# A change to a kernel

A Trainium2 kernel in raw Bass. Each change is traced through the code before it is run; then its result is given, and at the end why.

## The inputs

From the reference program:

~~~python
kernel_name = 'mk_gnn_preln_d2_gnn_r8_3f8e70'
~~~

The reference program's inputs, by name, type and shape:

~~~text
x: float32 [12500, 64]
src: int32 [212500]
dst: int32 [212500]
edge_attr_64: float32 [212500, 64]
L0_gnn_Wl: float32 [3, 64, 64]
L0_gnn_Wr: float32 [3, 64, 64]
L0_gnn_b: float32 [3, 64]
L1_gnn_W0: float32 [128, 64]
L1_gnn_b0: float32 [64]
L1_gnn_W1: float32 [64, 64]
L1_gnn_b1: float32 [64]
L1_gnn_W2: float32 [64, 64]
L1_gnn_b2: float32 [64]
~~~

## The kernel

This version passes the check below. Parts that the changes do not touch are left out, as marked.

~~~python
from contextlib import ExitStack
import concourse.bass as bass
from concourse import mybir
F32 = mybir.dt.float32
F16 = mybir.dt.float16
# ... lines 6 to 11 stand in the diff
N = 12500
E = 212500
D = 64
LAYERS = 3
EPS = 1e-5
GP = 125
GT = N // GP
GE = E // GP
P = 128
LO = 125
HI = N // LO
G = 5
# ... lines 24 to 43 stand in the diff
SPAN = 152
DMA_P = 112
assert LO * SR * NS == E and GROUPS * G * NB == N and ROW * ROWS == E
def dense_path(nc, x, src, dst, attr, Wl, Wr, b, W0, b0, W1, b1, W2, b2, out, verdict, used, kept):
    with ExitStack() as ctx:
        def sb(name, shape, dt=F32, stack=ctx):
            return stack.enter_context(nc.sbuf_tensor(name, shape, dt))
        def pb(name, shape, dt=F32, stack=ctx):
            return stack.enter_context(nc.psum_tensor(name, shape, dt))
        def sem(name, stack=ctx):
            used.append(stack.enter_context(nc.semaphore(name)))
# ... lines 55 to 61 stand in the diff
        low = sb("low", [P, GROUPS * NB], F16)
        col = sb("col", [P, GROUPS * NB], F16)
        rel = sb("rel", [LO, NS * SR], F16)
        base_i = sb("base_i", [1, NS], I32)
        ident = sb("ident", [P, P])
        wl = sb("wl", [P, LAYERS, D])
        wr = sb("wr", [D + 1, LAYERS, D])
        w0a = sb("w0a", [P, D])
        w0v = sb("w0v", [D, D])
        w1 = sb("w1", [D, D])
        w2 = sb("w2", [D, D])
# ... lines 73 to 79 stand in the diff
        constants = sem("constants")
        sp_turns, act_turns, pe_turns, pool_turns = sem("sp_turns"), sem("act_turns"), sem("pe_turns"), sem("pool_turns")
        def by_tile(a):
            return a.rearrange("(h p) d -> p h d", p=LO)
        with ExitStack() as part:
            def psb(name, shape, dt=F32):
                return sb("p_" + name, shape, dt, part)
            X = psb("X", [LO, HI, D])
            Y = psb("Y", [LO, HI, D])
            stat = psb("stat", [LO, 3, HI])
            heads_i = psb("heads_i", [1, ROWS], I32)
            heads_f = psb("heads_f", [1, ROWS])
            heads = psb("heads", [GROUPS, ROWS])
            ones = psb("ones", [1, P])
            limit_i = psb("limit_i", [GROUPS, NB], I32)
# ... lines 95 to 112 left out
            def ps(name):
                return sem("p_" + name, part)
# ... lines 115 to 128 left out
            def _(sp):
# ... lines 130 to 135 left out
                sp.dma_start(wl[0:D, :, :], Wl.rearrange("l i o -> i l o")).then_inc(ld_w, 16)
                sp.dma_start(wl[D:P, :, :], Wl.rearrange("l i o -> i l o")).then_inc(ld_w, 16)
# ... lines 138 to 140 left out
                sp.dma_start(w0a[D:P, :], W0[0:D, :]).then_inc(ld_w, 16)
# ... lines 142 to 152 left out
                sp.dma_start(rcnt_d.rearrange("o (b g f) -> (o g) b f", g=GROUPS, f=G), cnt[:, :, :]).then_inc(cnt_stored, 16)
# ... lines 154 to 158 left out
            def _(pool):
                nc.gpsimd.memset(ones[:, :], 1.0).then_inc(constants, 1)
                nc.gpsimd.iota(limit_i[:, :], pattern=[[BLOCK, NB]], base=0, channel_multiplier=G).then_inc(limits_ok, 1)
                nc.gpsimd.memset(ident[:, :], 0.0).then_inc(pool_step, 1)
                nc.gpsimd.memset(flags[:, :], 0.0).then_inc(constants, 1)
                pool.wait_ge(pool_step, 1)
                nc.gpsimd.affine_select(out=ident[:, :], in_=ident[:, :], compare_op=ALU.not_equal, fill=1.0,
                                        base=0, pattern=[[-1, P]], channel_multiplier=1).then_inc(constants, 1)
                pool.wait_ge(row_ok, 1)
                for t in range(NB):
                    if t >= 4:
                        pool.wait_ge(row_used, t - 3)
                    nc.gpsimd.indirect_dma_start(
                        out=rows[:, t % 4, :], out_offset=None, in_=dst.rearrange("(r c) -> r c", c=ROW),
                        in_offset=bass.IndirectOffsetOnAxis(ap=row_i[:, t:t + 1], axis=0)).then_inc(row_in[t % 4], 16)
                pool.wait_ge(begin_ok, 1)
                for list_, to, win_in in ((dst, wd, dst_in), (src, ws, src_in)):
                    for t in range(NB):
                        nc.gpsimd.indirect_dma_start(
                            out=to[:, t, :], out_offset=None, in_=list_.unsqueeze(1),
                            in_offset=bass.IndirectOffsetOnAxis(ap=begin_i[:, t:t + 1], axis=0)).then_inc(win_in, 16)
# ... lines 180 to 182 left out
            def _(pe):
                pe.wait_ge(constants, 3)
                pe.wait_ge(heads_f_ok, 1)
                nc.tensor.matmul(ps_S[0][0:GROUPS, 0:ROWS], ones[:, 0:GROUPS], heads_f[:, :], start=True, stop=True).then_inc(heads_ps, 1)
                pe.wait_ge(base_f_ok, 1)
                nc.tensor.matmul(ps_mix[0:LO, 0:NS], ones[:, 0:LO], base_f[:, :], start=True, stop=True).then_inc(base_ps, 1)
                pe.wait_ge(normed, 1)
                for t in range(NB):
                    if t >= 2:
                        pe.wait_ge(h_copied, t - 1)
                    for k in range(SUBS):
                        last = nc.tensor.transpose(ps_build[t % 2][0:D, 0, LO * k:LO * (k + 1)], Y[:, SUBS * t + k, :], ident[0:LO, 0:LO])
                    last.then_inc(h_turned, 1)
                pe.wait_ge(c_ok, 1)
                for t in range(NB):
# ... lines 198 to 200 left out
                    nc.tensor.transpose(ps_S[t % 2][:, 256:256 + GROUPS], hi_f[:, t, :], ident[0:GROUPS, 0:GROUPS]).then_inc(idx_turned, 1)
            @block.scalar
            def _(act):
# ... lines 204 to 208 left out
                nc.scalar.activation(H[0][:, :, 0:D], Y[:, :, :], ACT.Copy).then_inc(act_step, 1)
                act.wait_ge(act_step, 1)
                nc.scalar.activation(X[:, :, :], H[0][:, :, 0:D], ACT.Copy, scale=LOW_SCALE).then_inc(halved, 1)
                for t in range(NB):
# ... lines 213 to 215 left out
                    nc.scalar.copy(hT_sb[:, t % 2, :], ps_build[t % 2][0:D, 0, 0:BLOCK]).then_inc(h_copied, 1)
                for t in range(NB):
                    act.wait_ge(idx_turned, t + 1)
                    nc.scalar.copy(low[:, GROUPS * t:GROUPS * (t + 1)], ps_S[t % 2][:, 0:GROUPS])
                    nc.scalar.copy(col[:, GROUPS * t:GROUPS * (t + 1)], ps_S[t % 2][:, 256:256 + GROUPS]).then_inc(idx_copied, 1)
            @block.vector
            def _(dve):
                count = [0]
                def step(ins):
                    count[0] += 1
                    ins.then_inc(dve_step, 1)
                    dve.wait_ge(dve_step, count[0])
# ... lines 228 to 251 left out
                step(nc.vector.scalar_tensor_tensor(begin_f[:, :], row_f[:, :], float(ROW), begin_f[:, :], ALU.mult, ALU.add))
                step(nc.vector.tensor_scalar(begin_f[:, :], begin_f[:, :], float(E - P), None, ALU.min))
# ... lines 254 to 259 left out
                v = stat[:, 1, :]
                step(nc.vector.tensor_reduce(v, X[:, :, :], AX.X, ALU.add))
                nc.vector.tensor_scalar(v, v, 1.0 / D, EPS, ALU.mult, ALU.add).then_inc(varied, 1)
                dve.wait_ge(rooted, 1)
                step(nc.vector.reciprocal(v, v))
                step(nc.vector.tensor_tensor(Y[:, :, :], Y[:, :, :], v.unsqueeze(2).broadcast_to((LO, HI, D)), ALU.mult))
                nc.vector.tensor_scalar(Y[:, :, :], Y[:, :, :], 0.0, None, ALU.max).then_inc(normed, 1)
# ... lines 267 to 273 stand in the diff
                step(nc.vector.tensor_copy(rel3, rel_i[:, :, :]))
                dve.wait_ge(base_ps, 1)
                step(nc.vector.tensor_tensor(rel3, rel3, ps_mix[0:LO, 0:NS].unsqueeze(2).broadcast_to((LO, NS, SR)), ALU.subtract))
                in_span = Y2[:, 0:NS * SR]
                nc.vector.tensor_copy(rel[:, :], rel_f)
                step(nc.vector.tensor_scalar(in_span, rel_f, 0.0, None, ALU.is_ge))
                step(nc.vector.scalar_tensor_tensor(in_span, rel_f, SPAN - 0.5, in_span, ALU.is_lt, ALU.mult))
                step(nc.vector.tensor_reduce(flags[0:LO, 1:2], in_span, AX.X, ALU.add))
                dve.wait_ge(dst_in, 16 * NB)
                step(nc.vector.tensor_copy(off[:, :, :], wd[:, :, :]))
                step(nc.vector.tensor_tensor(off[:, :, :], off[:, :, :], limit[:, :].unsqueeze(2).broadcast_to((GROUPS, NB, P)), ALU.subtract))
                step(nc.vector.tensor_scalar(ok[:, :, :], off[:, :, :], 0.0, None, ALU.is_ge))
                step(nc.vector.scalar_tensor_tensor(ok[:, :, :], off[:, :, :], G - 0.5, ok[:, :, :], ALU.is_lt, ALU.mult))
# ... lines 287 to 289 left out
                step(nc.vector.tensor_scalar(hi_f[:, :, :], lo_f[:, :, :], -float(LO // 2), 1.0 / LO, ALU.add, ALU.mult))
                step(nc.vector.tensor_scalar(hi_f[:, :, :], hi_f[:, :, :], magic, None, ALU.add))
                step(nc.vector.tensor_scalar(hi_f[:, :, :], hi_f[:, :, :], magic, None, ALU.subtract))
                step(nc.vector.scalar_tensor_tensor(lo_f[:, :, :], hi_f[:, :, :], -float(LO), lo_f[:, :, :], ALU.mult, ALU.add))
                step(nc.vector.scalar_tensor_tensor(hi_f[:, :, :], hi_f[:, :, :], float(G), off[:, :, :], ALU.mult, ALU.add))
                step(nc.vector.scalar_tensor_tensor(hi_f[:, :, :], hi_f[:, :, :], 1.0, ok[:, :, :], ALU.add, ALU.mult))
                nc.vector.tensor_scalar(hi_f[:, :, :], hi_f[:, :, :], -1.0, None, ALU.add).then_inc(c_ok, 1)
                for f in range(G):
                    step(nc.vector.tensor_scalar(ok[:, :, :], off[:, :, :], float(f), None, ALU.is_equal))
                    step(nc.vector.tensor_reduce(cnt[:, :, f], ok[:, :, :], AX.X, ALU.add))
# ... lines 300 to 308 stand in the diff
        hT_out = sb("hT_out", [D, BLOCK])
        scaled = [sb(f"scaled{i}", [P, BLOCK]) for i in range(2)]
        halves = sb("halves", [LO, SUBS, 2 * D], F16)
        big = sb("big", [LO, SUBS, D])
# ... lines 313 to 320 stand in the diff
                eng.wait_ge(s_, v_)
            eng.sem_inc(turns, 1)
        class Node:
            def __init__(self, layer, stack):
                def s(name):
                    return sem(f"{name}{layer}", stack)
                self.summed = [s("summed_a"), s("summed_b")]
                self.scaled = [s("scaled_a"), s("scaled_b")]
# ... lines 329 to 337 left out
        def node_pe_mix(pe, nd, l, j):
            hold(pe, pe_turns, nd.scaled[0], j + 1, (nd.scaled[1], j + 1), (nd.hT_in, 16 * j + 16))
            for k in range(SUBS):
                to, at = ps_mix[0:LO, D * k:D * (k + 1)], slice(LO * k, LO * (k + 1))
                nc.tensor.matmul(to, scaled[0][:, at], wl[:, l, :], start=True, stop=False)
                nc.tensor.matmul(to, scaled[1][:, at], wl[:, l, :], start=False, stop=False)
                last = nc.tensor.matmul(to, hT_in[:, at], wr[:, l, :], start=False, stop=True)
            last.then_inc(nd.mixed, 1)
        def node_pe_turn(pe, nd, j):
            hold(pe, pe_turns, nd.acted, j + 1)
            for k in range(SUBS):
                last = nc.tensor.transpose(ps_turn[0:D, LO * k:LO * (k + 1)], h_rows[:, k, :], ident[0:LO, 0:LO])
            last.then_inc(nd.turned, 1)
        def node_dve_scale(dve, nd, half, j):
            dve.wait_ge(nd.in_, 16 * j + 16)
            dve.wait_ge(nd.summed[half], j + 1)
            nc.vector.tensor_tensor(scaled[half][:, :], ps_S[half][:, 0:BLOCK], rcb[:, :], ALU.mult).then_inc(nd.scaled[half], 1)
        def node_dve_low(dve, nd, j):
            dve.wait_ge(nd.acted, j + 1)
            dve.wait_ge(nd.big, j + 1)
            nc.vector.scalar_tensor_tensor(halves[:, :, D:2 * D], h_rows[:, :, :], LOW_SCALE, big[:, :, :],
                                           ALU.mult, ALU.subtract).then_inc(nd.step, 1)
            nc.vector.tensor_reduce(top[:, 0:1], h_rows[:, :, :], AX.XY, ALU.max).then_inc(nd.step, 1)
            dve.wait_ge(nd.step, 2 * j + 2)
            nc.vector.tensor_tensor(flags[0:LO, 3:4], flags[0:LO, 3:4], top[:, 0:1], ALU.max).then_inc(nd.low, 1)
        def node_act_relu(act, nd, j):
# ... lines 364 to 366 left out
            nc.scalar.activation(halves[:, :, 0:D], mixed, ACT.Relu).then_inc(nd.high, 1)
# ... lines 368 to 372 left out
        def node_pool(pool, nd, l, j):
            hold(pool, pool_turns, nd.high, j + 1)
            nc.gpsimd.tensor_scalar(big[:, :, :], halves[:, :, 0:D], LOW_SCALE, None, ALU.mult).then_inc(nd.big, 1)
            hold(pool, pool_turns, nd.low, j + 1)
            nc.gpsimd.tensor_copy(H[(l + 1) % 2][:, bass.ds(SUBS * j, SUBS), :], halves[:, :, :]).then_inc(nd.placed, 1)
        def node_sp_load(sp, nd, l, j, first=False):
            if not first:
                hold(sp, sp_turns, nd.scaled[0], j, (nd.scaled[1], j), (nd.mixed, j))
            sp.dma_start(rcb[:, :], rcnt_d[0:1, bass.ds(BLOCK * j, BLOCK)].broadcast_to((P, BLOCK))).then_inc(nd.in_, 16)
            sp.dma_start(hT_in[0:D, :], h_T[l][:, bass.ds(BLOCK * j, BLOCK)]).then_inc(nd.hT_in, 16)
        def node_sp_store(sp, nd, l, j):
            hold(sp, sp_turns, nd.copied, j + 1)
            sp.dma_start(h_T[l + 1][:, bass.ds(BLOCK * j, BLOCK)], hT_out[:, :]).then_inc(nd.stored, 16)
# ... lines 386 to 404 stand in the diff
                body(1, 1)
                with eng.Fori(1, (NB - 1) // 2) as m:
                    body(m * 2, 0)
                    body(m * 2 + 1, 1)
                for i in range(NB - 1, NB + 2):
                    body(i, i % 2)
            def does(i, lag):
                return 0 <= i - lag < NB if isinstance(i, int) else True
            @block.sync
            def _(sp):
                def body(i, par):
# ... lines 416 to 424 stand in the diff
                turns(sp, body)
                sp.wait_ge(a_stored[0], 16 * CHUNKS * ((NB + 1) // 2))
                sp.wait_ge(a_stored[1], 16 * CHUNKS * (NB // 2))
                sp.wait_ge(nd.summed[1], NB)
                sp.wait_ge(rows_ok, NB)
                for c in range(CHUNKS):
                    load_chunk(sp, 1, 0, c)
                sp.wait_ge(nd.stored, 16 * NB)
            @block.gpsimd
# ... lines 434 to 454 stand in the diff
            def _(pe):
                pe.wait_ge(iota_ok, 4)
                def body(i, par):
                    for k in range(UNITS):
                        if does(i, 0):
                            slot = k % OH_SLOTS
                            pe.wait_ge(onehots, i * UNITS + k + 1)
                            if slot == POOL_SLOT:
# ... lines 463 to 488 stand in the diff
            def _(act):
                def body(i, par):
                    for k in range(UNITS):
                        if does(i, 0):
                            more = []
                            if k == 0 and not (isinstance(i, int) and i < 2):
                                more = [(nd.summed[1], i - 1)]
# ... lines 496 to 507 stand in the diff
            def _(dve):
                nc.vector.memset(hT_in[D:D + 1, :], 1.0).then_inc(iota_ok, 1)
# ... lines 510 to 539 stand in the diff
                nc.vector.tensor_reduce(flags[:, 2:3], rowmax[:, :], AX.X, ALU.max).then_inc(rows_ok, 1)
        def layer(l):
            last_layer = l == LAYERS - 1
            with ExitStack() as part:
                def ls(name):
                    return sem(f"l{l}_{name}", part)
                def lsb(name, shape, dt=F32):
                    return sb(f"l{l}_{name}", shape, dt, part)
                loaded = chunk_in[l - 1]
                nd = Node(l, part)
                consumed = [ls(f"consumed{c}") for c in range(CHUNKS - 1)] + [nd.summed[1]]
                if last_layer:
                    x_in = lsb("x_in", [LO, SUBS, D])
                    x1 = lsb("x1", [LO, SUBS, D])
# ... lines 554 to 557 left out
                    result = lsb("result", [LO, SUBS, D])
                    st = lsb("st", [LO, 3, SUBS])
                    h2T = lsb("h2T", [D, BLOCK])
                    y0 = lsb("y0", [D, BLOCK])
                    y1 = lsb("y1", [D, BLOCK])
                    x_ok, aggd, x1_ok, centred, squared, varied, rooted, normed, turned2, h2_ok = (
                        pool_dma_sem("l2_x_ok"), ls("aggd"), ls("x1_ok"), ls("centred"), ls("squared"), ls("varied"), ls("rooted"),
                        ls("normed"), ls("turned2"), ls("h2_ok"))
                    p0, y0_ok, p1, y1_ok, p2, x1b_ok, out_ok, out_stored, out_free, step = (
                        ls("p0"), ls("y0_ok"), ls("p1"), ls("y1_ok"), ls("p2"), ls("x1b_ok"), ls("out_ok"),
                        pool_dma_sem("l2_out_stored"), ls("out_free"), ls("step"))
                else:
                    iota_s = lsb("iota_s", [P, SPAN], F16)
                    edges = lsb("edges", [LO, 2, SR, D])
# ... lines 572 to 578 stand in the diff
                SE = A1S[:, :]
                node_rows = "(b k p) d -> b p k d"
                block = part.enter_context(nc.Block())
                def turns(eng, body):
                    body(0)
                    with eng.Fori(1, NB - 1) as b_:
                        body(b_)
                    body(NB - 1)
                    body(NB)
                def multiplies(t):
                    return not (isinstance(t, int) and t == NB)
                def is_last(t):
                    return isinstance(t, int) and t == NB - 1
# ... lines 592 to 604 left out
                def _(pool):
                    if not last_layer:
                        nc.gpsimd.memset(A1S[:, :], 0.0).then_inc(zeroed, 1)
# ... lines 608 to 613 left out
                    def body(t):
                        if multiplies(t):
# ... lines 616 to 618 left out
                            pool.dma_start(rcb[:, :], rcnt_d[0:1, bass.ds(t * BLOCK, BLOCK)].broadcast_to((P, BLOCK))).then_inc(nd.in_, 16)
                            pool.dma_start(hT_in[0:D, :], h_T[l][:, bass.ds(t * BLOCK, BLOCK)]).then_inc(nd.hT_in, 16)
# ... lines 621 to 625 left out
                        if has_node(t) and not last_layer:
                            node_pool(pool, nd, l, t - 1)
                            hold(pool, pool_turns, nd.copied, t)
                            pool.dma_start(h_T[l + 1][:, bass.ds((t - 1) * BLOCK, BLOCK)], hT_out[:, :]).then_inc(nd.stored, 16)
                            hold(pool, nd.free, nd.stored, t * 16)
                        if has_node(t) and last_layer:
                            hold(pool, pool_turns, x1_ok, t)
                            nc.gpsimd.tensor_tensor(x1b[:, :, :], x1[:, :, :], b2_bc[:, :, :], ALU.add).then_inc(x1b_ok, 1)
# ... lines 634 to 642 left out
                def superchunk(pe, t, k):
                    slot = k % 2
                    waits = [(esplit, t * SC + k + 1)]
                    if not (isinstance(t, int) and t == 0 and k < 2):
                        waits.append((eadded, t * SC + k - 1))
                    hold(pe, pe_turns, hot, t * SC + k + 1, *waits)
                    for r in range(SR):
                        last = nc.tensor.matmul(ps_build[slot][:, 0, 0:SPAN], edge_halves[:, slot, r, :], onehot[:, slot, r, :],
                                                start=r == 0, stop=r == SR - 1)
                    last.then_inc(esummed, 1)
                @block.tensor
                def _(pe):
                    def body(t):
                        for h in range(HI):
                            half, c = h // (HI // 2), h // CHUNK
                            if multiplies(t):
                                if h % (HI // 2) == 0 and has_node(t):
# ... lines 660 to 666 stand in the diff
                                if h % (HI // 2) == HI // 2 - 1:
                                    last.then_inc(nd.summed[half], 1)
                                if not last_layer and h % 25 == 20:
                                    superchunk(pe, t, h // 25)
                            if not has_node(t):
                                continue
                            j = t - 1
# ... lines 674 to 677 left out
                            if last_layer:
                                if h == 44:
                                    hold(pe, pe_turns, normed, t)
# ... lines 681 to 683 left out
                                if h == 52:
                                    hold(pe, pe_turns, h2_ok, t, (aggd, t))
                                    nc.tensor.matmul(ps_build[0][0:D, 0, 0:BLOCK], w0a[:, :], agg[:, :], start=True, stop=False)
                                    nc.tensor.matmul(ps_build[0][0:D, 0, 0:BLOCK], w0v[:, :], h2T[:, :], start=False, stop=True).then_inc(p0, 1)
                                if h == 64:
                                    hold(pe, pe_turns, y0_ok, t)
                                    nc.tensor.matmul(ps_build[0][0:D, 1, 0:BLOCK], w1[:, :], y0[:, :], start=True, stop=True).then_inc(p1, 1)
# ... lines 691 to 698 left out
                def _(act):
# ... lines 700 to 703 left out
                    def body(t):
                        if multiplies(t) and not last_layer:
# ... lines 706 to 708 left out
                            for k in range(SC):
                                slot = k % 2
                                act.wait_ge(edges_in[slot], (t * (SC // 2) + k // 2 + 1) * 32)
                                if not (isinstance(t, int) and t == 0 and k < 2):
                                    act.wait_ge(esummed, t * SC + k - 1)
                                nc.scalar.activation(edge_halves[:, slot, :, 0:D], edges[:, slot, :, :], ACT.Copy).then_inc(ehigh, 1)
                                act.wait_ge(eresid, t * SC + k + 1)
                                nc.scalar.activation(edge_halves[:, slot, :, D:2 * D], edges[:, slot, :, :], ACT.Copy,
                                                     scale=LOW_SCALE).then_inc(esplit, 1)
# ... lines 718 to 730 left out
                        if has_node(t) and last_layer:
# ... lines 732 to 738 left out
                            nc.scalar.activation(y0[:, :], ps_build[0][0:D, 0, 0:BLOCK], ACT.Relu, bias=b01[:, 0:1]).then_inc(y0_ok, 1)
# ... lines 740 to 744 left out
                def _(dve):
                    def hots(t, k):
                        slot = k % 2
                        dve.wait_ge(edges_in[slot], (t * (SC // 2) + k // 2 + 1) * 32)
# ... lines 749 to 756 left out
                        nc.vector.tensor_copy(relx[:, slot, :], rel[:, bass.ds(t * (SC * SR) + k * SR, SR)]).then_inc(relx_ok, 1)
                        dve.wait_ge(relx_ok, t * SC + k + 1)
                        for r in range(SR):
                            last = nc.vector.tensor_scalar(onehot[:, slot, r, :], iota_s[0:LO, :], relx[:, slot, r:r + 1], None, ALU.is_equal)
                        last.then_inc(hot, 1)
                    def add(t, k):
                        base = dve.value_load(base_i[0:1, bass.ds(t * SC + k, 1)], min_val=0, max_val=N - 1)
                        at = SE[:, bass.ds(base, SPAN)]
                        dve.wait_ge(esummed, t * SC + k + 1)
                        nc.vector.tensor_tensor(at, at, ps_build[k % 2][:, 0, 0:SPAN], ALU.add).then_inc(eadded, 1)
# ... lines 767 to 772 left out
                    def body(t):
                        if has_node(t):
                            node_dve_scale(dve, nd, 1, t - 1)
                        if has_node(t) and last_layer:
                            nc.vector.tensor_tensor(agg[:, :], SE[:, bass.ds((t - 1) * BLOCK, BLOCK)], rcb[:, :], ALU.mult).then_inc(aggd, 1)
# ... lines 778 to 780 left out
                            nc.vector.tensor_tensor(x1[:, :, :], ps_mix[0:LO, 0:SUBS * D].rearrange("p (k d) -> p k d", d=D),
                                                    x_in[:, :, :], ALU.add).then_inc(x1_ok, 1)
# ... lines 783 to 789 left out
                            nc.vector.tensor_scalar(st[:, 1, :], st[:, 1, :], 1.0 / D, EPS, ALU.mult, ALU.add).then_inc(varied, 1)
                            dve.wait_ge(rooted, t)
                            steps(t, 4, nc.vector.reciprocal(st[:, 2, :], st[:, 1, :]))
                            nc.vector.tensor_tensor(xc[:, :, :], xc[:, :, :], st[:, 2, :].unsqueeze(2).broadcast_to(wide),
                                                    ALU.mult).then_inc(normed, 1)
# ... lines 795 to 813 left out
                        if has_node(t) and last_layer:
# ... lines 815 to 817 left out
                            nc.vector.tensor_tensor(result[:, :, :], ps_build[1][0:LO, 0, 0:SUBS * D].rearrange("p (k d) -> p k d", d=D),
                                                    x1b[:, :, :], ALU.add).then_inc(out_ok, 1)
                            steps(t, 5, nc.vector.tensor_copy(st[:, 2, 0:1], st[:, 2, 1:2]))
                    turns(dve, body)
                    if not last_layer:
                        dve.wait_ge(emaxed, NS)
                        nc.vector.tensor_reduce(top[:, 1:2], emax[:, :], AX.X, ALU.max).then_inc(emaxed, 1)
                        dve.wait_ge(emaxed, NS + 1)
                        nc.vector.tensor_tensor(flags[0:LO, 3:4], flags[0:LO, 3:4], top[:, 1:2], ALU.max).then_inc(emaxed, 1)
        for l in range(1, LAYERS):
            layer(l)
        with ExitStack() as part:
            ones_c = sb("ones_c", [P, 1], F32, part)
            tests = sb("tests", [P, 4], F32, part)
            sums = sb("sums", [1, 4], F32, part)
            set_, tested, added, step = sem("v_set", part), sem("v_tested", part), sem("v_added", part), sem("v_step", part)
            block = part.enter_context(nc.Block())
            @block.gpsimd
            def _(pool):
                nc.gpsimd.memset(ones_c[:, :], 1.0).then_inc(set_, 1)
            @block.tensor
            def _(pe):
                pe.wait_ge(set_, 1)
                pe.wait_ge(tested, 1)
                nc.tensor.matmul(ps_mix[0:1, 0:4], ones_c[:, :], tests[:, :], start=True, stop=True).then_inc(added, 1)
# ... lines 843 to 849 stand in the diff
                nc.vector.tensor_scalar(sums[:, 2:4], ps_mix[0:1, 2:4], 0.5, None, ALU.is_gt).then_inc(step, 1)
                dve.wait_ge(step, 4)
                nc.vector.tensor_reduce(verdict[0:1, 0:1], sums[:, :], AX.X, ALU.max).then_inc(step, 1)
                dve.wait_ge(step, 5)
def general_path(nc, x, src, dst, attr, Wl, Wr, b, W0, b0, W1, b1, W2, b2, out):
    with ExitStack() as ctx:
        def sb(name, shape, dt=F32):
            return ctx.enter_context(nc.sbuf_tensor("g_" + name, shape, dt))
        def pb(name, shape, dt=F32):
            return ctx.enter_context(nc.psum_tensor("g_" + name, shape, dt))
        def sem(name):
            return ctx.enter_context(nc.semaphore("g_" + name))
        table = nc.dram_tensor("g_table", (N, D), F32).ap()
        sums = [nc.dram_tensor(f"g_sums{i}", (N + GP, D + 1), F32).ap() for i in range(LAYERS + 1)]
        by_part = "(p t) d -> p t d"
        X = sb("X", [GP, GT, D])
        H = sb("H", [GP, GT, D])
        S = sb("S", [GP, GT, D + 1])
# ... lines 868 to 872 left out
        earlier = sb("earlier", [GP, GP])
# ... lines 874 to 910 left out
        with ExitStack() as part:
            varied = part.enter_context(nc.semaphore("g_varied"))
            rooted = part.enter_context(nc.semaphore("g_rooted"))
            dve_step = part.enter_context(nc.semaphore("g_dve_step0"))
            zeroed = part.enter_context(nc.semaphore("g_zeroed"))
            normed = part.enter_context(nc.semaphore("g_normed"))
            stored = part.enter_context(nc.semaphore("g_stored0"))
            block = part.enter_context(nc.Block())
            @block.sync
            def _(sp):
# ... lines 921 to 934 left out
                for i in range(LAYERS + 1):
                    sp.dma_start(sums[i][0:N, :].rearrange(by_part, p=GP), S[:, :, :]).then_inc(stored, 16)
                    sp.dma_start(sums[i][N:N + GP, :], S[:, 0, :]).then_inc(stored, 16)
                sp.wait_ge(normed, 1)
                sp.dma_start(table.rearrange(by_part, p=GP), H[:, :, :]).then_inc(stored, 16)
# ... lines 940 to 961 left out
            def _(dve):
# ... lines 963 to 976 left out
                nc.vector.tensor_scalar(H[:, :, :], H[:, :, :], 0.0, None, ALU.max).then_inc(normed, 1)
        def edge_block(i):
            with ExitStack() as part:
                def s(name):
                    return part.enter_context(nc.semaphore(f"g_{name}{i}"))
                turns, indexed, transposed, equal, summed, ready = s("turns"), s("indexed"), s("transposed"), s("equal"), s("summed"), s("ready")
# ... lines 983 to 985 left out
                def _(pool):
                    with pool.Fori(0, GE) as j:
                        pool.wait_ge(indexed, j + 1)
                        pool.sem_inc(turns, 1)
                        if i < LAYERS:
                            nc.gpsimd.indirect_dma_start(
                                out=msg[:, 0:D], out_offset=None, in_=table[:, :],
                                in_offset=bass.IndirectOffsetOnAxis(ap=at_src[:, 0:1], axis=0)).then_inc(gathered, 16)
# ... lines 994 to 999 left out
                        nc.gpsimd.indirect_dma_start(
                            out=sums[i][:, :], out_offset=bass.IndirectOffsetOnAxis(ap=at_dst[:, 0:1], axis=0),
                            in_=comb[:, :], in_offset=None,
                            compute_op=ALU.add).then_inc(scattered, 16)
                        pool.wait_ge(scattered, 16 * j + 16)
                @block.tensor
                def _(pe):
                    with pe.Fori(0, GE) as j:
# ... lines 1008 to 1011 left out
                        nc.tensor.matmul(ps_comb[:, :], eq[:, :], msg[:, :], start=True, stop=True).then_inc(summed, 1)
                @block.vector
                def _(dve):
                    with dve.Fori(0, GE) as j:
                        def step(ins, k):
                            ins.then_inc(dve_step, 1)
                            dve.wait_ge(dve_step, 6 * j + k)
                        step(nc.vector.tensor_copy(at_src[:, :], src_i[:, bass.ds(j, 1)]), 1)
                        nc.vector.tensor_copy(dcol[:, :], dst_i[:, bass.ds(j, 1)]).then_inc(indexed, 1)
# ... lines 1021 to 1026 left out
                        nc.vector.tensor_tensor(at_dst[:, :], dup[:, :], dcol[:, :], ALU.add).then_inc(equal, 1)
                        dve.wait_ge(summed, j + 1)
# ... lines 1029 to 1031 left out
        def node_block(i):
            last = i == LAYERS
            with ExitStack() as part:
                def s(name):
                    return part.enter_context(nc.semaphore(f"g_{name}n{i}"))
# ... lines 1037 to 1043 left out
                def _(sp):
                    sp.dma_start(S[:, :, :], sums[i][0:N, :].rearrange(by_part, p=GP)).then_inc(landed, 16)
# ... lines 1046 to 1048 left out
                    sp.dma_start(to_dram.rearrange(by_part, p=GP), (X if last else H)[:, :, :]).then_inc(stored, 16)
# ... lines 1050 to 1078 left out
                def _(dve):
# ... lines 1080 to 1084 left out
                    with dve.Fori(0, GT) as t:
                        def step(ins, k):
                            ins.then_inc(dve_step, 1)
                            dve.wait_ge(dve_step, 3 * t + 2 + k)
                        def row(a):
                            return a[:, bass.ds(t, 1), 0:D].rearrange("p t d -> p (t d)")
                        step(nc.vector.tensor_scalar(cat[:, 0:D], row(S), rcnt[:, bass.ds(t, 1)], None, ALU.mult), 1)
                        nc.vector.tensor_copy(cat[:, D:2 * D], row(H)).then_inc(joined, 1)
# ... lines 1093 to 1162 left out
~~~

## The check

Each version is built for the chip and then run in the instruction-level simulator with its race detector on. The run must end, and the outputs must be finite and agree with the reference within bounds. A version can fail by a data race, a semaphore race, a deadlock, NaN or inf, wrong values, a read of memory that it has not written, or a refusal by the build. The simulator fills memory that was never written with NaN and refuses most reads of bytes that still belong to an earlier tile.

## Change 1, to the kernel above

~~~diff
--- before.py
+++ after.py
@@ -6,6 +6,7 @@
 F8 = mybir.dt.float8e4
 I32 = mybir.dt.int32
 U8 = mybir.dt.uint8
+U16 = mybir.dt.uint16
 ALU = mybir.AluOpType
 ACT = mybir.ActivationFunctionType
 AX = mybir.AxisListType
@@ -24,20 +25,27 @@
 BLOCK = 500
 NB = N // BLOCK
 GROUPS = BLOCK // G
-COLS = (HI + 1) * G
+HI2 = HI // 2
+HALF = HI2 * G
+COLS = HALF + G
+WORDS = HI2 * BLOCK
 SUBS = BLOCK // LO
-PAIR = 2
-UNITS = GROUPS // PAIR
+QUAD = 4
+UNITS = GROUPS // QUAD
 OH_SLOTS = 5
 POOL_SLOT = 4
 PS_SLOTS = 2
 ROW = 425
 ROWS = E // ROW
-COUNT_BITS = 87.5
+COUNT_MAX = 15.5
+BYTE = 256.0
+A_SCALE = 512.0
 LOW_SCALE = 2048.0
 MAX_H = 60000.0
 CHUNKS = 5
 CHUNK = HI // CHUNKS
+CHUNK_WORDS = WORDS // CHUNKS
+SE_WORDS = (HI2 + 1) * BLOCK // 2
 SC = 4
 SR = 17
 NS = NB * SC
@@ -55,7 +63,7 @@
             return used[-1]
         def pool_dma_sem(name):
             return kept.enter_context(nc.semaphore(name))
-        matrix = nc.dram_tensor("matrix", (NB, P, HI * BLOCK), U8).ap()
+        matrix = nc.dram_tensor("matrix", (NB, P, WORDS), U16).ap()
         h_T = [nc.dram_tensor(f"h_T{i}", (D, N), F32).ap() for i in range(LAYERS)]
         rcnt_d = nc.dram_tensor("rcnt_d", (1, N), F32).ap()
         H = [sb(f"H{i}", [LO, HI, 2 * D], F16) for i in range(2)]
@@ -73,7 +81,7 @@
         b01 = sb("b01", [D, 2])
         b2_bc = sb("b2_bc", [LO, SUBS, D])
         flags = sb("flags", [P, 4])
-        ps_build = [pb(f"ps_build{i}", [P, PAIR, 512]) for i in range(PS_SLOTS)]
+        ps_build = [pb(f"ps_build{i}", [P, 2, 512]) for i in range(PS_SLOTS)]
         ps_S = [pb(f"ps_S{i}", [P, 512]) for i in range(2)]
         ps_mix = pb("ps_mix", [P, 512])
         ps_turn = pb("ps_turn", [P, 512])
@@ -267,7 +275,8 @@
                 dve.wait_ge(halved, 1)
                 step(nc.vector.scalar_tensor_tensor(H[0][:, :, D:2 * D], Y[:, :, :], LOW_SCALE, X[:, :, :], ALU.mult, ALU.subtract))
                 dve.wait_ge(ld_w, 16 * 15)
-                step(nc.vector.tensor_scalar(wl[D:P, :, :], wl[D:P, :, :], 1.0 / LOW_SCALE, None, ALU.mult))
+                step(nc.vector.tensor_scalar(wl[0:D, :, :], wl[0:D, :, :], A_SCALE, None, ALU.mult))
+                step(nc.vector.tensor_scalar(wl[D:P, :, :], wl[D:P, :, :], A_SCALE / LOW_SCALE, None, ALU.mult))
                 step(nc.vector.tensor_scalar(w0a[D:P, :], w0a[D:P, :], 1.0 / LOW_SCALE, None, ALU.mult))
                 rel_f = Y2[:, NS * SR:2 * NS * SR]
                 rel3 = rel_f.rearrange("p (s r) -> p s r", r=SR)
@@ -300,9 +309,14 @@
                 step(nc.vector.tensor_reduce(flags[0:GROUPS, 0:1], cnt[:, :, :], AX.XY, ALU.add))
                 step(nc.vector.tensor_scalar(cnt[:, :, :], cnt[:, :, :], 1.0, None, ALU.max))
                 nc.vector.reciprocal(cnt[:, :, :], cnt[:, :, :]).then_inc(cnt_ok, 1)
-        A0 = sb("A0", [P, (HI + 1) * BLOCK], F8)
-        A1S = sb("A1S", [P, N + SPAN])
-        A1 = A1S[:, 0:(HI + 1) * BLOCK // 4].bitcast(F8)
+        A0 = sb("A0", [P, WORDS + BLOCK], U16)
+        A1S = sb("A1S", [P, SE_WORDS])
+        A1 = A1S[:, :].bitcast(U16)
+        def counts(a, q):
+            row = a[0:LO, (q // 2) * BLOCK:(q // 2 + 1) * BLOCK].bitcast(F8)
+            return row.rearrange("p (w b) -> p w b", b=2)[:, :, q % 2]
+        def tile_of(q):
+            return q // 2 + HI2 * (q % 2)
         rcb = sb("rcb", [P, BLOCK])
         hT_in = sb("hT_in", [D + 1, BLOCK])
         h_rows = sb("h_rows", [LO, SUBS, D])
@@ -313,8 +327,8 @@
         top = sb("top", [LO, 2])
         chunk_in = [[sem(f"chunk_in{l}_{c}") for c in range(CHUNKS)] for l in range(1, LAYERS)]
         def load_chunk(sp, l, t, c):
-            at = slice(c * CHUNK * BLOCK, (c + 1) * CHUNK * BLOCK)
-            sp.dma_start(A0[:, at].bitcast(U8), matrix[bass.ds(t, 1), :, at].rearrange("o p c -> (o p) c")).then_inc(chunk_in[l - 1][c], 16)
+            at = slice(c * CHUNK_WORDS, (c + 1) * CHUNK_WORDS)
+            sp.dma_start(A0[:, at], matrix[bass.ds(t, 1), :, at].rearrange("o p c -> (o p) c")).then_inc(chunk_in[l - 1][c], 16)
         def hold(eng, turns, sem_, value, *more):
             eng.wait_ge(sem_, value)
             for s_, v_ in more:
@@ -386,19 +400,21 @@
             hold(sp, nd.free, nd.stored, 16 * j + 16)
         with ExitStack() as part:
             iota_c = sb("iota_c", [P, 512], F16, part)
-            onehot_c = sb("onehot_c", [P, OH_SLOTS, PAIR, COLS], F16, part)
-            onehot_l = sb("onehot_l", [P, OH_SLOTS, PAIR, P], F16, part)
+            onehot_c = sb("onehot_c", [P, OH_SLOTS, QUAD, 256], F16, part)
+            onehot_l = sb("onehot_l", [P, OH_SLOTS, QUAD, P], F16, part)
             rowmax = sb("rowmax", [P, NB], F32, part)
-            colx = sb("colx", [P, 2, GROUPS], F32, part)
+            colx = sb("colx", [P, 2, 3, GROUPS], F32, part)
+            colw = sb("colw", [P, 2, 2, GROUPS], F32, part)
             def bs(name):
                 return sem("b_" + name, part)
             iota_ok, onehots, built, evacuated, agged, rows_ok = (
                 bs("iota_ok"), bs("onehots"), bs("built"), bs("evacuated"), bs("agged"), bs("rows_ok"))
             a_stored = [bs("a_stored0"), bs("a_stored1")]
-            colx_ok, pool_onehots = bs("colx_ok"), bs("pool_onehots")
+            colx_ok, pool_onehots, colx_step = bs("colx_ok"), bs("pool_onehots"), bs("colx_step")
             nd = Node(0, part)
             A = [A0[:, :], A1]
-            countrow = [a[:, HI * BLOCK:(HI + 1) * BLOCK].bitcast(U8) for a in A]
+            windows = [p_[:, :, :].rearrange("p b (w c) -> p (b w) c", c=256)[:, :, 0:COLS] for p_ in ps_build]
+            countrow = [a[:, WORDS:WORDS + BLOCK] for a in A]
             block = part.enter_context(nc.Block())
             def turns(eng, body):
                 body(0, 0)
@@ -416,9 +432,9 @@
                     if does(i, 1):
                         hold(sp, sp_turns, evacuated, i * UNITS)
                         for c in range(CHUNKS):
-                            at = slice(c * CHUNK * BLOCK, (c + 1) * CHUNK * BLOCK)
+                            at = slice(c * CHUNK_WORDS, (c + 1) * CHUNK_WORDS)
                             sp.dma_start(matrix[bass.ds(i - 1, 1), :, at].rearrange("o p c -> (o p) c"),
-                                         A[1 - par][:, at].bitcast(U8)).then_inc(a_stored[1 - par], 16)
+                                         A[1 - par][:, at]).then_inc(a_stored[1 - par], 16)
                         node_sp_load(sp, nd, 0, i - 1, first=isinstance(i, int) and i == 1)
                     if does(i, 2):
                         node_sp_store(sp, nd, 0, i - 2)
@@ -434,21 +450,36 @@
             def _(pool):
                 nc.gpsimd.iota(iota_c[:, :], pattern=[[1, 512]], base=0, channel_multiplier=0,
                                allow_small_or_imprecise_dtypes=True).then_inc(iota_ok, 1)
-                nc.gpsimd.memset(onehot_c[:, :, :, BLOCK:BLOCK + 1], 1.0).then_inc(iota_ok, 1)
-                nc.gpsimd.memset(onehot_c[:, :, :, BLOCK + 1:COLS], 0.0).then_inc(iota_ok, 1)
+                nc.gpsimd.memset(onehot_c[:, :, :, HALF:HALF + 1], 1.0).then_inc(iota_ok, 1)
+                nc.gpsimd.memset(onehot_c[:, :, :, HALF + 1:COLS], 0.0).then_inc(iota_ok, 1)
                 pool.sem_inc(nd.free, 1)
                 pool.sem_inc(nd.placed, 1)
+                def word_columns(i, par):
+                    if not (isinstance(i, int) and i < 2):
+                        hold(pool, pool_turns, onehots, (i - 1) * UNITS)
+                    raw, high = colw[:, par, 0, :], colw[:, par, 1, :]
+                    nc.gpsimd.tensor_copy(raw, col[:, bass.ds(i * GROUPS, GROUPS)]).then_inc(colx_step, 1)
+                    nc.gpsimd.tensor_copy(colx[:, par, 1, :], low[:, bass.ds(i * GROUPS, GROUPS)]).then_inc(colx_step, 1)
+                    hold(pool, pool_turns, colx_step, i * 5 + 2)
+                    nc.gpsimd.tensor_scalar(high, raw, float(HALF), None, ALU.is_ge).then_inc(colx_step, 1)
+                    hold(pool, pool_turns, colx_step, i * 5 + 3)
+                    nc.gpsimd.tensor_scalar(colx[:, par, 2, :], high, BYTE - 1.0, 1.0, ALU.mult, ALU.add).then_inc(colx_step, 1)
+                    nc.gpsimd.tensor_scalar(colx[:, par, 0, :], high, -float(HALF), 0.0, ALU.mult, ALU.add).then_inc(colx_step, 1)
+                    hold(pool, pool_turns, colx_step, i * 5 + 5)
+                    nc.gpsimd.tensor_tensor(colx[:, par, 0, :], colx[:, par, 0, :], raw, ALU.add).then_inc(colx_ok, 1)
                 def body(i, par):
+                    if does(i, 0):
+                        word_columns(i, par)
                     for k in range(UNITS):
                         if does(i, 0) and k % OH_SLOTS == POOL_SLOT:
                             more = [(built, i * UNITS + k + 1 - OH_SLOTS)] if not (isinstance(i, int) and i == 0 and k < OH_SLOTS) else []
                             hold(pool, pool_turns, colx_ok, i + 1, *more)
-                            for g in range(PAIR):
-                                at = PAIR * k + g
-                                last = nc.gpsimd.tensor_scalar(onehot_l[:, POOL_SLOT, g, :], iota_c[:, 0:P], colx[:, 1, at:at + 1],
+                            for g in range(QUAD):
+                                at = QUAD * k + g
+                                last = nc.gpsimd.tensor_scalar(onehot_l[:, POOL_SLOT, g, :], iota_c[:, 0:P], colx[:, par, 1, at:at + 1],
                                                                None, ALU.is_equal)
                             last.then_inc(pool_onehots, 1)
-                        if does(i, 2) and k == 28:
+                        if does(i, 2) and k == 14:
                             node_pool(pool, nd, 0, i - 2)
                 turns(pool, body)
             @block.tensor
@@ -463,26 +494,25 @@
                                 pe.wait_ge(pool_onehots, i * (UNITS // OH_SLOTS) + k // OH_SLOTS + 1)
                             if not (isinstance(i, int) and i == 0 and k < PS_SLOTS):
                                 pe.wait_ge(evacuated, i * UNITS + k + 1 - PS_SLOTS)
-                            for g in range(PAIR):
-                                last = nc.tensor.matmul(ps_build[k % PS_SLOTS][:, g, 0:COLS], onehot_l[:, slot, g, :],
-                                                        onehot_c[:, slot, g, :], start=True, stop=True)
+                            for g in range(QUAD):
+                                last = nc.tensor.matmul(windows[k % PS_SLOTS][:, g, :], onehot_l[:, slot, g, :],
+                                                        onehot_c[:, slot, g, 0:COLS], start=True, stop=True)
                             last.then_inc(built, 1)
                         if does(i, 1):
                             if k == 0:
                                 more = [(nd.scaled[0], i - 1)] if not (isinstance(i, int) and i == 1) else []
                                 hold(pe, pe_turns, evacuated, i * UNITS, *more)
-                            if k == UNITS // 2 and not (isinstance(i, int) and i == 1):
-                                hold(pe, pe_turns, nd.scaled[1], i - 1)
-                            half = k // (UNITS // 2)
-                            for q in range(2):
-                                h = 2 * k + q
-                                last = nc.tensor.matmul(ps_S[half][:, 0:BLOCK], H[0][:, h, :], A[1 - par][0:LO, h * BLOCK:(h + 1) * BLOCK],
-                                                        start=h % (HI // 2) == 0, stop=h % (HI // 2) == HI // 2 - 1)
-                            if k % (UNITS // 2) == UNITS // 2 - 1:
-                                last.then_inc(nd.summed[half], 1)
-                        if does(i, 2) and k == 8:
+                            for q in range(QUAD * k, QUAD * k + QUAD):
+                                half = q // HI2
+                                if q == HI2 and not (isinstance(i, int) and i == 1):
+                                    hold(pe, pe_turns, nd.scaled[1], i - 1)
+                                last = nc.tensor.matmul(ps_S[half][:, 0:BLOCK], H[0][:, tile_of(q), :], counts(A[1 - par], q),
+                                                        start=q % HI2 == 0, stop=q % HI2 == HI2 - 1)
+                                if q % HI2 == HI2 - 1:
+                                    last.then_inc(nd.summed[half], 1)
+                        if does(i, 2) and k == 4:
                             node_pe_mix(pe, nd, 0, i - 2)
-                        if does(i, 2) and k == 18:
+                        if does(i, 2) and k == 9:
                             node_pe_turn(pe, nd, i - 2)
                 turns(pe, body)
             @block.scalar
@@ -496,12 +526,12 @@
                                 more.append((rows_ok, i - 1))
                                 more.append((a_stored[par], (i - par) * (8 * CHUNKS)))
                             hold(act, act_turns, built, i * UNITS + k + 1, *more)
-                            to = A[par].rearrange("p (h g f) -> p g h f", h=HI + 1, f=G)[:, PAIR * k:PAIR * (k + 1), :, :]
-                            nc.scalar.activation(to, ps_build[k % PS_SLOTS][:, :, 0:COLS].rearrange("p g (h f) -> p g h f", f=G),
-                                                 ACT.Copy, saturate=True).then_inc(evacuated, 1)
-                        if does(i, 2) and k == 10:
+                            to = A[par].rearrange("p (h g f) -> p g h f", h=HI2 + 1, f=G)[:, QUAD * k:QUAD * (k + 1), :, :]
+                            nc.scalar.activation(to, windows[k % PS_SLOTS].rearrange("p g (h f) -> p g h f", f=G),
+                                                 ACT.Copy).then_inc(evacuated, 1)
+                        if does(i, 2) and k == 5:
                             node_act_relu(act, nd, i - 2)
-                        if does(i, 2) and k == 22:
+                        if does(i, 2) and k == 11:
                             node_act_turn(act, nd, i - 2)
                 turns(act, body)
             @block.vector
@@ -510,30 +540,27 @@
                 dve.wait_ge(iota_ok, 4)
                 def body(i, par):
                     if does(i, 0):
-                        if not (isinstance(i, int) and i == 0):
-                            dve.wait_ge(built, i * UNITS)
-                        nc.vector.tensor_copy(colx[:, 0, :], col[:, bass.ds(i * GROUPS, GROUPS)])
-                        nc.vector.tensor_copy(colx[:, 1, :], low[:, bass.ds(i * GROUPS, GROUPS)]).then_inc(colx_ok, 1)
                         dve.wait_ge(colx_ok, i + 1)
                     for k in range(UNITS):
                         if does(i, 0):
                             slot = k % OH_SLOTS
                             if not (isinstance(i, int) and i == 0 and k < OH_SLOTS):
                                 dve.wait_ge(built, i * UNITS + k + 1 - OH_SLOTS)
-                            for g in range(PAIR):
-                                at = PAIR * k + g
-                                last = nc.vector.tensor_scalar(onehot_c[:, slot, g, 0:BLOCK], iota_c[:, 0:BLOCK], colx[:, 0, at:at + 1], None, ALU.is_equal)
+                            for g in range(QUAD):
+                                at = QUAD * k + g
+                                last = nc.vector.tensor_scalar(onehot_c[:, slot, g, 0:HALF], iota_c[:, 0:HALF], colx[:, par, 0, at:at + 1],
+                                                               colx[:, par, 2, at:at + 1], ALU.is_equal, ALU.mult)
                                 if slot != POOL_SLOT:
-                                    last = nc.vector.tensor_scalar(onehot_l[:, slot, g, :], iota_c[:, 0:P], colx[:, 1, at:at + 1], None, ALU.is_equal)
+                                    last = nc.vector.tensor_scalar(onehot_l[:, slot, g, :], iota_c[:, 0:P], colx[:, par, 1, at:at + 1], None, ALU.is_equal)
                             last.then_inc(onehots, 1)
-                        if does(i, 1) and k == UNITS // 2 + 4:
+                        if does(i, 1) and k == UNITS // 2 + 2:
                             node_dve_scale(dve, nd, 0, i - 1)
-                        if does(i, 1) and k == 2:
+                        if does(i, 1) and k == 1:
                             dve.wait_ge(evacuated, i * UNITS)
                             nc.vector.tensor_reduce(rowmax[:, bass.ds(i - 1, 1)], countrow[1 - par], AX.X, ALU.max).then_inc(rows_ok, 1)
-                        if does(i, 2) and k == 3:
+                        if does(i, 2) and k == 2:
                             node_dve_scale(dve, nd, 1, i - 2)
-                        if does(i, 2) and k == 26:
+                        if does(i, 2) and k == 13:
                             node_dve_low(dve, nd, i - 2)
                 turns(dve, body)
                 dve.wait_ge(rows_ok, NB)
@@ -572,7 +599,7 @@
                     edge_halves = lsb("edge_halves", [LO, 2, SR, 2 * D], F16)
                     onehot = lsb("onehot", [LO, 2, SR, SPAN], F16)
                     relx = lsb("relx", [LO, 2, SR])
-                    emax = lsb("emax", [LO, NS])
+                    emax = low[0:LO, 0:2 * NS].bitcast(F32)
                     edges_in = [ls("edges_in0"), ls("edges_in1")]
                     hot, esummed, eadded, relx_ok, zeroed = ls("hot"), ls("esummed"), ls("eadded"), ls("relx_ok"), ls("zeroed")
                     ehigh, eresid, esplit, emaxed = ls("ehigh"), ls("eresid"), ls("esplit"), ls("emaxed")
@@ -660,7 +687,7 @@
                                     hold(pe, pe_turns, nd.scaled[half], t)
                                 if h % CHUNK == 0:
                                     hold(pe, pe_turns, loaded[c], t * 16 + 16)
-                                last = nc.tensor.matmul(ps_S[half][:, 0:BLOCK], H[l % 2][:, h, :], A0[0:LO, h * BLOCK:(h + 1) * BLOCK],
+                                last = nc.tensor.matmul(ps_S[half][:, 0:BLOCK], H[l % 2][:, tile_of(h), :], counts(A0[:, :], h),
                                                         start=h % (HI // 2) == 0, stop=h % (HI // 2) == HI // 2 - 1)
                                 if h % CHUNK == CHUNK - 1 and h < HI - 1:
                                     last.then_inc(consumed[c], 1)
@@ -843,7 +870,7 @@
             @block.vector
             def _(dve):
                 nc.vector.tensor_copy(tests[:, 0:2], flags[:, 0:2]).then_inc(step, 1)
-                nc.vector.tensor_scalar(tests[:, 2:3], flags[:, 2:3], COUNT_BITS, None, ALU.is_gt).then_inc(step, 1)
+                nc.vector.tensor_scalar(tests[:, 2:3], flags[:, 2:3], COUNT_MAX, None, ALU.is_gt).then_inc(step, 1)
                 nc.vector.tensor_scalar(tests[:, 3:4], flags[:, 3:4], MAX_H, None, ALU.is_gt).then_inc(tested, 1)
                 dve.wait_ge(added, 1)
                 nc.vector.tensor_scalar(sums[:, 0:2], ps_mix[0:1, 0:2], float(E), None, ALU.not_equal).then_inc(step, 1)
~~~

### Trace

1. Diff by hunk, in order.
- Constants: HI2=50, HALF=250, COLS=255, WORDS=25000, QUAD=4, UNITS=25, COUNT_MAX=15.5, A_SCALE=512, CHUNK_WORDS=5000, SE_WORDS=12750.
- DRAM `matrix` becomes U16, 25000 words per row.
- `ps_build` keeps its shape [P, 2, 512], two banks per slot.
- `wl` gains a scale of 512 on both halves.
- A0, A1S and A1 are resized; `counts` and `tile_of` are added; `load_chunk` counts words.
- `onehot_c`, `onehot_l`, `colx`, `colw`, semaphore `colx_step`, `windows` and `countrow` change.
- SP stores U16. Pool gains `word_columns`. PE, ACT and DVE have new unit numbers.
- `emax` moves into `low`. Layer matmuls use `counts`. The verdict threshold changes.

2. Encoding. Does one U16 hold two counts that read back as fp8? `word_columns` computes high = (col >= 250), scale = 255*high+1, and column = -250*high + col. For col 499: 1, 256, 249. For col -1 (edge outside the group): 0, 1, -1, which matches no iota value. PSUM sums count_lo + 256*count_hi, at most 15*257 = 3855, exact in fp32 and within U16. A byte c of 0 to 7 is the subnormal c*2^-9; from 8 to 15 it is (1+(c-8)/8)*2^-6, again c*2^-9. The factor 512 restores it. The old 87.5 sat just below 88, the fp8 pattern of 16, so 15.5 is the same bound. The Trainium skill does not say how TensorE treats fp8 subnormals; nothing printed contradicts ordinary arithmetic.

3. Scale use. `scaled` carries the factor 1/512 and meets only `wl` in `node_pe_mix`. Rows 0:D get 512, rows D:P get 512/2048, after `dve.wait_ge(ld_w, 16 * 15)`. `w0a` serves the edge sums, which do not come from the matrix, and is not scaled by 512. The three layers agree.

4. Layout. ACT writes word h*500 + g*5 + f, h = 0..50, total 25500 = WORDS+BLOCK. `counts(a, q)` takes words (q//2)*500 onward, byte q%2. q=0 is tile 0; q=1 is tile 50; q=99 is row 49, high byte, tile 49+50=99. That matches col = hi*5+f with 250 subtracted. `countrow` is h=50, whose column 250 is memset to 1 and 251..254 to 0; column 255 is outside 0:COLS. No unwritten operand is read.

5. PSUM. A window is 255 floats at 256-float steps, so it stays in one bank and two windows share it. Does the second `start=True` harm the first? The Trainium skill's PSUM page states that `first_mm` clears bits, not data, and each window here is one complete matmul. The ACT read waits for `built`, incremented on the fourth; reuse waits `evacuated` i*25+k-1, the unit two earlier. That order is complete.

6. `colx_step`. Per i: two copies reach 5i+2, `high` 5i+3, two scalars 5i+5, then `colx_ok` i+1. The waits name 5i+2, 5i+3, 5i+5. i=0: 2, 3, 5; i=12: 62, 63, 65; i=24: 122, 123, 125. Only Pool increments, so no foreign increment can satisfy a wait.

7. Buffer reuse of `colx[:, par]`. At i=2 Pool waits `onehots` >= 25, DVE's last unit of i=0. At i=24 it waits 575, the end of i=22. Pool's own reads at i-2 ended before its `built` waits in i-1. DVE lost its `built` wait of i*UNITS, but each slot still waits i*25+k+1-5; at i=1, k=0 this is 21, the last use of slot 0 (k=20). The removed wait protected only the single-buffered `colx`.

8. Lost transitivity. Formerly `colx_ok` came from DVE after `iota_ok` 4, and Pool reads `iota_c`. Now Pool signals itself. Is the iota complete? It is earlier on the same engine than the instructions whose `colx_step` and `colx_ok` Pool waits for. The skill's GPSIMD page says each core starts the next instruction after its share of the previous one and completion needs all eight, so a later completion covers the iota. DVE and PE still wait `iota_ok` 4 themselves.

9. Deadlock over the node stages, iteration i.
- DVE k=1 waits `evacuated` 25i: all of i-1's one-hots exist.
- DVE k=2 waits `summed[1]` i-1, from PE q=99 in i-1.
- PE k=4 mixes; ACT k=5 relu; PE k=9 turn; ACT k=11.
- DVE k=13 waits `big`, which Pool issues at k=14. Pool's slot unit at k=14 first waits `built` 25i+10, needing k<=9 only; DVE has issued through 13. Pool then needs `high` from ACT k=5 and issues `big`; `low` follows. No cycle.
- DVE k=14 waits `summed[0]`, fired at q=49 in PE k=12. PE's q=50 hold on `scaled[1]` i-1 was met at DVE k=2.
- SP's load waits `mixed` i-1, from PE k=4; DVE k=14 needs that load afterwards. SP's later wait on `copied` follows ACT k=11. Parts of the ACT helpers are left out.
- Next-iteration start: DVE waits `colx_ok` i+1; Pool must finish i-1, whose k=24 needs `built` (i-1)*25+20, already supplied.
These close at first, middle and drain trips alike.

10. Matrix buffer reuse. ACT k=0 at i=2 waits `summed[1]` 1, `rows_ok` 1, `a_stored[0]` 2*40=80 = one block's five DMAs. At i=24: 960 = 12 blocks. `load_chunk` c covers 5000 words = 10 pair rows = h 20c to 20c+19, equal to CHUNK, and `consumed` fires at h%20==19. Chunk and tile agree.

11. SE. `A1S` holds 12750 floats; the largest access ends at 12499+152 = 12651. A1 is 25500 U16. Both fit.

12. `emax`: 200 F16 of `low` are 100 floats = NS, at a 4-byte aligned offset. The printed readers of `low` are in the earlier block, so nothing shown still needs those bytes.

13. Space, layer 1, padded to 32 bytes. H 51200; low+col 10048; rel 3424; base_i 416; ident 512; wl+wr 1536; four weights 1024; b01 32; b2_bc 1024; flags 32; A0+A1S 102016; rcb+hT_in 4032; h_rows 1024; hT_out 2016; scaled 4032; halves+big 2048; top 32: 184448. Layer: 320+8704+8704+10336+160 = 28224. Total 212672 against about 212,800, leaving about 130 bytes; the verdict tile is small. The old 416-byte `emax` would overflow, which its move avoids. The build block adds 1024+10240+5120+128+2400+1600, well below.

14. Legality. Two fp32 pointer scalars share a dtype. Pool touches only SBUF. ACT's U16 output is in SBUF. Matmul columns are 255 and 500. The moving fp8 operand at step 2 is an ordinary free step.

15. Weighing. No fault was found. The riskiest new accesses are the byte-strided fp8 reads of subnormals, closed for layout by `row.rearrange("p (w b) -> p w b", b=2)` and for scale by A_SCALE, and the Pool-built `colx`, closed by `hold(pool, pool_turns, onehots, (i - 1) * UNITS)`. Residual risk is the margin of about 130 bytes and subnormal handling. The forecast is a pass.

Verdict before the run: it passes the check (chance of passing: 82 in 100).

### Result

The version failed with a data race.

~~~text
PsumBankConflict: PSUM bank conflict (core 0): PE WRITE(ps_build0) and the earlier Activation READ(ps_build0) both use PSUM bank 0, partitions 0-31, and nothing orders them: the earlier instruction is Activation instruction #104 and engine PE is only synchronized with Activation instructions through #103.
Prior Instruction I-3256 : ACT Activation out=[dt.uint16@A0_set+480:[[25500, 128], [5, 4], [500, 51], [1, 5]]] in=[dt.float32@ps_build0_set:[[1024, 128], [256, 4], [1, 255]], 0, 1, 0] func=ActivationFunctionType.Copy  update:S[b_evacuated]++1
Current Instruction I-1775 :  PE Matmult wait:S[b_evacuated]>=24 out=[dt.float32@ps_build0_set:[[1024, 128], [1, 255]]] in=[dt.float16@onehot_c_set:[[5120, 128], [1, 255]], dt.float16@onehot_l_set:[[2560, 128], [1, 128]]] start_tensor_calc=True stop_tensor_calc=True tile_size=(128, 128) tile_position=(0, 0) 
~~~

## Trying a fix

PE's wait for `b_evacuated` >= 24 is `i * UNITS + k + 1 - PS_SLOTS` at `i` = 1, `k` = 0, since 25 + 0 + 1 - 2 = 24. That wait allows for a slot last used two units earlier. But `QUAD = 4` makes `UNITS` 25, where it was 50, and `k % PS_SLOTS` restarts at 0 each turn. Unit 24 (`k` = 24) and unit 25 (`k` = 0) both take `windows[0]`, and only `evacuated` 25 covers ACT's read of unit 24. Its output offset, 480 = 20 * 24, confirms that unit. The repair here makes the slot alternate over all units. As `par` is the parity of `i` at every call of `body`, `(UNITS * par + k) % PS_SLOTS` does so. PE and ACT must change together. `OH_SLOTS` divides 25, so the one-hot slots are unaffected.

~~~diff
--- before.py
+++ after.py
@@ -496,5 +496,5 @@
                                 pe.wait_ge(evacuated, i * UNITS + k + 1 - PS_SLOTS)
                             for g in range(QUAD):
-                                last = nc.tensor.matmul(windows[k % PS_SLOTS][:, g, :], onehot_l[:, slot, g, :],
+                                last = nc.tensor.matmul(windows[(UNITS * par + k) % PS_SLOTS][:, g, :], onehot_l[:, slot, g, :],
                                                         onehot_c[:, slot, g, 0:COLS], start=True, stop=True)
                             last.then_inc(built, 1)
@@ -528,5 +528,5 @@
                             hold(act, act_turns, built, i * UNITS + k + 1, *more)
                             to = A[par].rearrange("p (h g f) -> p g h f", h=HI2 + 1, f=G)[:, QUAD * k:QUAD * (k + 1), :, :]
-                            nc.scalar.activation(to, windows[k % PS_SLOTS].rearrange("p g (h f) -> p g h f", f=G),
+                            nc.scalar.activation(to, windows[(UNITS * par + k) % PS_SLOTS].rearrange("p g (h f) -> p g h f", f=G),
                                                  ACT.Copy).then_inc(evacuated, 1)
                         if does(i, 2) and k == 5:
~~~

Unit 25 now takes `windows[1]`, last used by unit 23, whose evacuation is the 24th that PE waits for. The same holds at every turn boundary, and ACT picks the slot by the same formula. No wait, count or byte of memory changes, so no new deadlock can arise. What remains is a fault that the early stop hid, most likely in the fp8 byte reads or in the later layers. Chance of passing: 86 in 100.

The patched version passed the check.

The pass bears out that the unchanged wait suffices once the slot follows the running unit number on PE and ACT, though the patched version was not run on a chip. The patch cures the fault and gives up nothing: both slots still overlap, and no wait was added. Another place to mend is the wait: at `k` = 0 of each later turn, PE could wait for `evacuated` to reach `i * UNITS`, at the cost of the overlap there.

## Why change 1 failed

Two engines that touch one PSUM bank and quadrant must be ordered. The Trainium skill's PSUM page states that a TensorE write against a ScalarE read there raises `PSUM_COLLISION` and can spoil the read, so on a chip the evacuated counts could be wrong. Before the change `UNITS` was even, so `k % PS_SLOTS` equalled the running unit number modulo `PS_SLOTS` and the same wait sufficed.

The trace in hindsight. Step 5 went wrong. It says "reuse waits `evacuated` i*25+k-1, the unit two earlier. That order is complete." The value is right, but the step took the unit two earlier to be the slot's last user and traced no trip across a turn boundary. `UNITS = GROUPS // QUAD`, `PS_SLOTS = 2` and `windows[k % PS_SLOTS]` showed the mismatch before the run.

Step 7 made the same boundary check for the one-hot slots, where 5 divides 25, and was right. Step 15's "No fault was found" falls with step 5. The total of step 13 recounts to 212672 bytes, and the counts in steps 6 and 10 also hold.

To carry over. When a change alters the trip count of an inner loop whose index picks a slot modulo n while the wait counts units across outer trips, check that n divides the new trip count. Otherwise compare the last units of one outer trip with the first of the next.
